# Two-layer relational graph convolution with residual and layer norm: semaphores split by engine, PSUM laid out one bank per use at a time, residual input, index staging and register-held waits reworked

A Trainium2 kernel in raw Bass, reviewed for correctness before it was run.

## The reference

~~~python
import numpy as np
import jax
import jax.numpy as jnp
def _softmax(x, axis=-1):
    return jax.nn.softmax(x, axis=axis)
def _gelu(x):
    return jax.nn.gelu(x, approximate=True)
def _silu(x):
    return jax.nn.silu(x)
def _sigmoid(x):
    return jax.nn.sigmoid(x)
def _layernorm(x, axis=-1, eps=1e-05):
    m = jnp.mean(x, axis=axis, keepdims=True)
    v = jnp.var(x, axis=axis, keepdims=True)
    return (x - m) / jnp.sqrt(v + eps)
def _scatter_add(tgt, idx, src, axis=0):
    return tgt.at[idx].add(src)
def _segment_sum(src, seg, n):
    return jax.ops.segment_sum(src, seg, n)
kernel_name = 'mk_gnn_resnorm_d1_gnn_r8_d672a9'
def setup_inputs(seed: int=0):
    np.random.seed(seed)
    _w = jnp.asarray
    def _rec_inputs():
        import jax
        import jax.numpy as jnp
        _gk = jax.random.key(seed)
        x = -8.776e-05 + 1 * jax.random.normal(jax.random.fold_in(_gk, 1), (2500, 256), jnp.float32)
        src = jax.random.randint(jax.random.fold_in(_gk, 2), (80000,), 0, 2500, jnp.int32)
        dst = jnp.minimum((2500 * jax.random.uniform(jax.random.fold_in(_gk, 3), (80000,)) ** 2.0).astype(jnp.int32), 19999)
        _o = jnp.argsort(dst, stable=True)
        src = src[_o]
        dst = dst[_o]
        edge_type_8 = jax.random.randint(jax.random.fold_in(_gk, 12), (80000,), 0, 8, jnp.int32)
        return (x, src, dst, edge_type_8)
    x, src, dst, edge_type_8 = _rec_inputs()
    def _L0_gnn_setup():
        import jax, jax.numpy as jnp
        import numpy as np
        N_NODES = 2500
        N_EDGES = 40000
        D = 256
        R = 8
        def _xavier(key, shape):
            fan_in, fan_out = (shape[-2], shape[-1])
            bound = float(np.sqrt(6.0 / (fan_in + fan_out)))
            return jax.random.uniform(key, shape, jnp.float32, -bound, bound)
        def _rgcn_layer(x, W, self_w, b, src, dst, edge_type, num_nodes):
            xW = jnp.einsum('ni,rio->rno', x, W)
            msg = xW[edge_type, src]
            agg = jax.ops.segment_sum(msg, dst, num_segments=num_nodes)
            return agg + x @ self_w + b
        key = jax.random.key(seed)
        ks = jax.random.split(key, 10)
        x = jax.random.normal(ks[0], (N_NODES, D), jnp.float32)
        edge_index = jax.random.randint(ks[1], (2, N_EDGES), 0, N_NODES)
        edge_type = jax.random.randint(ks[2], (N_EDGES,), 0, R)
        W1 = _xavier(ks[3], (R, D, D))
        self_w1 = _xavier(ks[4], (D, D))
        b1 = jnp.zeros((D,), jnp.float32)
        W2 = _xavier(ks[5], (R, D, D))
        self_w2 = _xavier(ks[6], (D, D))
        b2 = jnp.zeros((D,), jnp.float32)
        return {'x': x, 'W1': W1, 'self_w1': self_w1, 'b1': b1, 'W2': W2, 'self_w2': self_w2, 'b2': b2, 'edge_index': edge_index, 'edge_type': edge_type}
    _L0_gnn_all = _L0_gnn_setup()
    _L0_gnn_in = {k: v for k, v in _L0_gnn_all.items() if k in ('W1', 'self_w1', 'b1', 'W2', 'self_w2', 'b2')}
    del _L0_gnn_all
    return {'x': x, 'src': src, 'dst': dst, 'edge_type_8': edge_type_8, 'L0_gnn_W1': _L0_gnn_in['W1'], 'L0_gnn_self_w1': _L0_gnn_in['self_w1'], 'L0_gnn_b1': _L0_gnn_in['b1'], 'L0_gnn_W2': _L0_gnn_in['W2'], 'L0_gnn_self_w2': _L0_gnn_in['self_w2'], 'L0_gnn_b2': _L0_gnn_in['b2']}
def reference(x, src, dst, edge_type_8, L0_gnn_W1, L0_gnn_self_w1, L0_gnn_b1, L0_gnn_W2, L0_gnn_self_w2, L0_gnn_b2):
    import jax
    import jax.numpy as jnp
    def _L0_gnn_ref(x, W1, self_w1, b1, W2, self_w2, b2, edge_index, edge_type):
        import jax, jax.numpy as jnp
        import numpy as np
        N_NODES = 2500
        N_EDGES = 40000
        D = 256
        R = 8
        def _xavier(key, shape):
            fan_in, fan_out = (shape[-2], shape[-1])
            bound = float(np.sqrt(6.0 / (fan_in + fan_out)))
            return jax.random.uniform(key, shape, jnp.float32, -bound, bound)
        def _rgcn_layer(x, W, self_w, b, src, dst, edge_type, num_nodes):
            xW = jnp.einsum('ni,rio->rno', x, W)
            msg = xW[edge_type, src]
            agg = jax.ops.segment_sum(msg, dst, num_segments=num_nodes)
            return agg + x @ self_w + b
        src, dst = (edge_index[0], edge_index[1])
        h = _rgcn_layer(x, W1, self_w1, b1, src, dst, edge_type, N_NODES)
        h = jax.nn.relu(h)
        out = _rgcn_layer(h, W2, self_w2, b2, src, dst, edge_type, N_NODES)
        return out
    edge_index = jnp.stack([src, dst])
    x = _layernorm(x + _L0_gnn_ref(x, L0_gnn_W1, L0_gnn_self_w1, L0_gnn_b1, L0_gnn_W2, L0_gnn_self_w2, L0_gnn_b2, edge_index, edge_type_8), axis=-1)
    return x
_drawn_inputs = setup_inputs
def setup_inputs(seed=0):
    import zlib
    import numpy as np
    out = dict(_drawn_inputs(seed))
    spreads = {'L0_gnn_b1': (0.0, 0.37), 'L0_gnn_b2': (0.0, 0.8)}
    factors = {}
    for name, (base, spread) in spreads.items():
        noise = np.random.default_rng([zlib.crc32(name.encode()), seed]).standard_normal(out[name].shape)
        drawn = base * np.exp(spread * noise) if base else spread * noise
        out[name] = jnp.asarray(drawn.astype(out[name].dtype))
    for name, factor in factors.items():
        out[name] = (out[name] * factor).astype(out[name].dtype)
    return out
~~~

## The kernel before

This version failed with a semaphore race:

~~~text
SemaphoreRace: Pool (I-131) waits for semaphore $102 s_const >= 1, which can be met by Pool (I-127) (incremented it to 1) and also by DVE (I-1693) (incremented it to 2): on hardware the wait may pass after either.
~~~

~~~python
from contextlib import ExitStack
import concourse.bass as bass
from concourse import mybir
F32 = mybir.dt.float32
I32 = mybir.dt.int32
U32 = mybir.dt.uint32
ALU = mybir.AluOpType
ACT = mybir.ActivationFunctionType
AX = mybir.AxisListType
def gnn_resnorm(nc, x, src, dst, edge_type, w1, self_w1, b1, w2, self_w2, b2, out):
    N, D = x.shape
    E = src.shape[0]
    R = w1.shape[0]
    P = 128
    HALVES = D // P
    TILES = E // P
    SPAN = P // R
    COLS = SPAN * R
    NODES = 125
    NT = N // NODES
    NC = NODES * R
    LP = 125
    LT = TILES // LP
    RING = 12
    BODY = 2 * RING
    LOOPS = TILES // BODY
    REST = TILES - LOOPS * BODY
    LISTED = TILES - REST + RING
    OH = 4
    PIECES = 6
    MARGIN = 6
    EPS = 1e-5
    ACC = (N + SPAN) * R
    assert HALVES == 2 and TILES * P == E and NT * NODES == N and LP * LT == TILES
    assert REST == 1 and COLS == P and RING // 2 == PIECES
    with ExitStack() as ctx:
        def sb(name, shape, dt):
            return ctx.enter_context(nc.sbuf_tensor(name, shape, dt))
        def ps(name, shape, dt=F32):
            return ctx.enter_context(nc.psum_tensor(name, shape, dt))
        def sem(name):
            return ctx.enter_context(nc.semaphore(name))
        sums = sb("sums", [P, HALVES, ACC], F32)
        weights = sb("weights", [P, R + 1, HALVES, D], F32)
        rows = sb("rows", [P, RING, D], F32)
        onehot = sb("onehot", [P, OH, COLS], F32)
        packed = sb("packed", [P, HALVES, R, NODES], F32)
        own = sb("own", [NODES, D], F32)
        own_t = sb("own_t", [P, HALVES, NODES], F32)
        result = sb("result", [NODES, D], F32)
        src_col = sb("src_col", [P, LISTED], mybir.dt.uint16)
        key_col = sb("key_col", [P, LISTED], mybir.dt.uint16)
        src_now = sb("src_now", [P, 2, RING], U32)
        key_now = sb("key_now", [P, 2, RING], F32)
        ident = sb("ident", [P, P], F32)
        offset_row = sb("offset_row", [1, TILES + 7], I32)
        bias = sb("bias", [1, D], F32)
        ones = sb("ones", [1, P], F32)
        zero = sb("zero", [P, 1], F32)
        scalars_row = sb("scalars_row", [1, 32], I32)
        shift = sb("shift", [P, 1], F32)
        row_sum = sb("row_sum", [NODES, NT], F32)
        neg_mean = sb("neg_mean", [NODES, NT], F32)
        square_sum = sb("square_sum", [NODES, NT], F32)
        spread = sb("spread", [NODES, NT], F32)
        src_list = rows[0:LP, 0:5, :].rearrange("p a b -> p (a b)")[:, 0:LT * P].bitcast(I32)
        dst_list = rows[0:LP, 3:6, :].rearrange("p a b -> p (a b)")[:, 0:LT * P].bitcast(I32)
        typ_list = rows[0:LP, 6:9, :].rearrange("p a b -> p (a b)")[:, 0:LT * P].bitcast(I32)
        src_f = rows[0:LP, 9:12, :].rearrange("p a b -> p (a b)")[:, 0:LT * P]
        scratch = packed.rearrange("p a b c -> p (a b c)")
        key_f = scratch[0:LP, 0:LT * P]
        least = scratch[0:LP, 640:645]
        most = scratch[0:LP, 648:653]
        offset_f = scratch[0:LP, 656:661].bitcast(I32)
        width = scratch[0:LP, 664:669]
        widest = scratch[0:LP, 672:673]
        limit = scratch[0:NT, 680:681]
        last_f = scratch[0:NT, 681:682]
        offsets_nt = own.rearrange("p a -> p a")
        tile_no = scratch[0:NT, 704:704 + TILES]
        offsets_nt = scratch[0:NT, 1332:1332 + TILES].bitcast(I32)
        reach = rows[0:NT, 0:3, :].rearrange("p a b -> p (a b)")[:, 0:TILES]
        iota_sb = result[0:1, 0:1]
        product = [ps(f"product{i}", [P, HALVES, COLS]) for i in range(OH)]
        ps_out = ps("ps_out", [NODES, D])
        ps_own = ps("ps_own", [P, HALVES, NODES])
        ps_iota = ps("ps_iota", [P, COLS])
        ps_prep = ps("ps_prep", [P, 512])
        hidden = nc.dram_tensor("hidden", (N, D), F32).ap()
        offset_dram = nc.dram_tensor("offset_dram", (1, TILES), I32).ap()
        s_lists = sem("s_lists")
        s_small = sem("s_small")
        s_const = sem("s_const")
        s_prep = sem("s_prep")
        s_prep_mm = sem("s_prep_mm")
        s_prep_out = sem("s_prep_out")
        s_off_st = sem("s_off_st")
        s_off_ld = sem("s_off_ld")
        s_last = sem("s_last")
        s_tables = sem("s_tables")
        s_tables_end = sem("s_tables_end")
        s_scalars = sem("s_scalars")
        s_iota = sem("s_iota")
        staged = sem("staged")
        keyed = sem("keyed")
        landed = [sem(f"landed{j}") for j in range(RING)]
        hot = sem("hot")
        multiplied = sem("multiplied")
        added = sem("added")
        weights_in = sem("weights_in")
        own_in = sem("own_in")
        own_turned = sem("own_turned")
        own_t_ready = sem("own_t_ready")
        packed_ready = sem("packed_ready")
        cleared = sem("cleared")
        transformed = sem("transformed")
        result_ready = sem("result_ready")
        hidden_out = sem("hidden_out")
        stat = sem("stat")
        x_staged = sem("x_staged")
        x_landed = sem("x_landed")
        x_hot = sem("x_hot")
        x_multiplied = sem("x_multiplied")
        x_dve = sem("x_dve")
        s_var = sem("s_var")
        s_sd = sem("s_sd")
        s_rstd = sem("s_rstd")
        s_norm_a = sem("s_norm_a")
        s_norm_v = sem("s_norm_v")
        s_out = sem("s_out")
        block = ctx.enter_context(nc.Block())
        LAST, PASSES = 0, NT
        M0, A0 = RING, OH
        def rows_before(layer, j):
            return layer * (LOOPS * 2 + (1 if j < REST else 0)) * 16
        @block.sync
        def _(sp):
            sp.dma_start(dst_list, dst.rearrange("(p e) -> p e", p=LP)).then_inc(s_lists, 16)
            sp.dma_start(src_list, src.rearrange("(p e) -> p e", p=LP)).then_inc(s_lists, 16)
            sp.dma_start(typ_list, edge_type.rearrange("(p e) -> p e", p=LP)).then_inc(s_lists, 16)
            sp.wait_ge(s_prep, 2)
            sp.dma_start(offset_dram.rearrange("a (p t) -> (a p) t", p=LP), offset_f).then_inc(s_off_st, 16)
            sp.wait_ge(s_off_st, 16)
            sp.dma_start(offset_row[:, 0:TILES], offset_dram).then_inc(s_off_ld, 16)
            sp.dma_start(offsets_nt, offset_dram.broadcast_to((NT, TILES))).then_inc(s_off_ld, 16)
            for layer, (w, sw, b, table) in enumerate(((w1, self_w1, b1, x), (w2, self_w2, b2, hidden))):
                if layer:
                    sp.wait_ge(transformed, layer * NT)
                for r in range(R):
                    sp.dma_start(weights[:, r, :, :], w[r].rearrange("(h p) o -> p h o", p=P)).then_inc(weights_in, 16)
                sp.dma_start(weights[:, R, :, :], sw.rearrange("(h p) o -> p h o", p=P)).then_inc(weights_in, 16)
                sp.dma_start(bias[:, :], b.rearrange("(a o) -> a o", a=1)).then_inc(weights_in, 16)
                if layer:
                    sp.wait_ge(hidden_out, 16 * NT)
                with sp.Fori(0, NT) as n:
                    sp.wait_ge(transformed, n + layer * NT)
                    sp.dma_start(own[:, :], table[bass.ds(n * NODES, NODES), :]).then_inc(own_in, 16)
                    if layer == 0:
                        sp.wait_ge(result_ready, n + 1)
                        sp.dma_start(hidden[bass.ds(n * NODES, NODES), :], result[:, :]).then_inc(hidden_out, 16)
            normal = sums[:, 0, 0:N * R].rearrange("p (n c) -> p n c", n=NT)[:, :, 0:D]
            out_v = out.rearrange("(n p) d -> p n d", p=NODES)
            cut = NODES // 16 * 16
            for half, done in ((0, s_norm_v), (1, s_norm_a)):
                sp.wait_ge(done, NT // 2)
                a, z = half * NT // 2, (half + 1) * NT // 2
                sp.dma_start(out_v[0:cut, a:z, :], normal[0:cut, a:z, :]).then_inc(s_out, 16)
                sp.dma_start(out_v[cut:NODES, a:z, :], normal[cut:NODES, a:z, :]).then_inc(s_out, 16)
            sp.wait_ge(s_out, 64)
        @block.gpsimd
        def _(pool):
            pool.memset(ident[:, :], 0.0).then_inc(s_const, 1)
            pool.wait_ge(s_const, 1)
            pool.affine_select(out=ident[:, :], in_=ident[:, :], compare_op=ALU.not_equal, fill=1.0,
                               base=0, pattern=[[-1, P]], channel_multiplier=1).then_inc(s_const, 1)
            pool.iota(onehot[:, 0, :], [[1, COLS]], base=0, channel_multiplier=0,
                      allow_small_or_imprecise_dtypes=True).then_inc(s_iota, 1)
            pool.iota(tile_no, [[1, TILES]], base=1, channel_multiplier=0,
                      allow_small_or_imprecise_dtypes=True).then_inc(s_last, 1)
            pool.iota(limit, [[1, 1]], base=NC, channel_multiplier=NC,
                      allow_small_or_imprecise_dtypes=True).then_inc(s_last, 1)
            def gather(table, buf, index):
                return pool.indirect_dma_start(out=rows[:, buf, :], out_offset=None, in_=table,
                                               in_offset=bass.IndirectOffsetOnAxis(ap=index, axis=0))
            pool.wait_ge(s_scalars, 2)
            passes = pool.value_load(scalars_row[0:1, PASSES:PASSES + 1], min_val=0, max_val=N // SPAN + 1)
            for layer, table in enumerate((x, hidden)):
                if layer:
                    pool.wait_ge(hidden_out, 16 * NT)
                with pool.If(passes > 0):
                    with pool.Fori(0, passes):
                        with pool.Fori(0, TILES):
                            pool.wait_ge(x_staged, 1)
                            pool.sem_clear(x_staged)
                            gather(table, 0, src_now[:, 0, 0:1]).then_inc(x_landed, 16)
                with pool.Fori(0, LOOPS) as c:
                    for j in range(BODY):
                        if j % RING == 0:
                            pool.wait_ge(staged, 2 * c + (layer * (2 * LOOPS + 1) + j // RING + 1))
                        pool.wait_ge(s_scalars, 2)
                        pool.wait_ge(multiplied, BODY * c + (M0 + layer * TILES + j - RING + 1))
                        gather(table, j % RING, src_now[:, j // RING, j % RING:j % RING + 1]).then_inc(landed[j % RING], 16)
                pool.wait_ge(staged, (layer + 1) * (2 * LOOPS + 1))
                pool.wait_ge(multiplied, M0 + layer * TILES + TILES - RING)
                gather(table, 0, src_now[:, 0, 0:1]).then_inc(landed[0], 16)
        @block.tensor
        def _(pe):
            pe.nop().then_inc(multiplied, M0)
            pe.wait_ge(s_const, 2)
            for k, lst in enumerate((key_f, src_f)):
                pe.wait_ge(s_prep, 3 + k)
                for i in range(LT):
                    g = LT * k + i
                    if g >= 4:
                        pe.wait_ge(s_tables, g - 3)
                    pe.transpose(ps_prep[:, (g % 4) * P:(g % 4) * P + LP], lst[:, i * P:(i + 1) * P],
                                 ident[0:LP, 0:LP]).then_inc(s_prep_mm, 1)
            pe.wait_ge(s_prep, 5)
            pe.transpose(product[0][0:1, 0, 0:LP], widest, ident[0:LP, 0:LP]).then_inc(s_prep_mm, 1)
            pe.wait_ge(s_prep, 7)
            pe.transpose(product[1][0:1, 0, 0:NT], last_f, ident[0:NT, 0:NT]).then_inc(s_prep_mm, 1)
            pe.wait_ge(s_scalars, 2)
            passes = pe.value_load(scalars_row[0:1, PASSES:PASSES + 1], min_val=0, max_val=N // SPAN + 1)
            node = pe.alloc_register("node")
            last = pe.alloc_register("last")
            def piece(layer, k):
                n = pe.snap(node, min_val=0, max_val=NT - 1)
                if k == 0:
                    if layer == 0:
                        pe.wait_ge(weights_in, 16 * (R + 2))
                    else:
                        pe.wait_ge(weights_in, 32 * (R + 2))
                    pe.wait_ge(own_in, 16 * n + 16 * (layer * NT + 1))
                    for h in range(HALVES):
                        mm = pe.transpose(ps_own[:, h, :], own[:, h * P:(h + 1) * P], ident[0:NODES, 0:NODES])
                    mm.then_inc(own_turned, 1)
                    pe.wait_ge(result_ready, n + layer * NT)
                    pe.matmul(ps_out[:, :], ones[0:1, 0:NODES], bias[:, :], start=True, stop=False)
                    pe.wait_ge(packed_ready, n + (layer * NT + 1))
                parts = [(h, r) for r in range(R) for h in range(HALVES)]
                cuts = [0, 1, 4, 7, 10, 13, 16]
                for h, r in parts[cuts[k]:cuts[k + 1]]:
                    pe.matmul(ps_out[:, :], packed[:, h, r, :], weights[:, r, h, :], start=False, stop=False)
                if k == PIECES - 1:
                    if layer:
                        pe.matmul(ps_out[:, :], ident[0:NODES, 0:NODES], own[:, :], start=False, stop=False)
                    pe.wait_ge(own_t_ready, n + (layer * NT + 1))
                    for h in range(HALVES):
                        mm = pe.matmul(ps_out[:, :], own_t[:, h, :], weights[:, R, h, :],
                                       start=False, stop=(h == HALVES - 1))
                    mm.then_inc(transformed, 1)
            def multiply(layer, t, buf, oh, hot_need, landed_need, added_need):
                pe.wait_ge(hot, hot_need)
                pe.wait_ge(landed[buf], landed_need)
                pe.wait_ge(added, added_need)
                for h in range(HALVES):
                    mm = pe.matmul(product[oh][:, h, :], rows[:, buf, h * P:(h + 1) * P], onehot[:, oh, :],
                                   start=True, stop=True)
                mm.then_inc(multiplied, 1)
            for layer in range(2):
                with pe.If(passes > 0):
                    with pe.Fori(0, passes):
                        with pe.Fori(0, TILES):
                            pe.wait_ge(x_hot, 1)
                            pe.sem_clear(x_hot)
                            pe.wait_ge(x_landed, 16)
                            pe.sem_clear(x_landed)
                            for h in range(HALVES):
                                mm = pe.matmul(product[0][:, h, :], rows[:, 0, h * P:(h + 1) * P],
                                               onehot[:, 0, :], start=True, stop=True)
                            mm.then_inc(x_multiplied, 1)
                pe.reg_mov(node, 0)
                pe.reg_load(last, scalars_row[0:1, LAST:LAST + 1])
                with pe.Fori(0, LOOPS) as c:
                    for j in range(BODY):
                        t0 = layer * TILES + j
                        multiply(layer, None, j % RING, j % OH,
                                 BODY * c + (t0 + 1),
                                 32 * c + (rows_before(layer, j % RING) + 16 * (j // RING + 1)),
                                 BODY * c + (A0 + t0 + 1 - OH))
                        if j % 2 == 1:
                            q, k = j // RING, (j % RING) // 2
                            done = BODY * c + RING * q
                            with pe.If(pe.snap(last, min_val=0, max_val=TILES) + MARGIN <= done):
                                piece(layer, k)
                                if k == PIECES - 1:
                                    pe.reg_add(node, node, 1)
                                    pe.reg_load(last, scalars_row[0:1, bass.ds(pe.snap(node, min_val=0, max_val=NT - 1), 1)])
                multiply(layer, None, 0, (LOOPS * BODY) % OH, (layer + 1) * TILES,
                         rows_before(layer + 1, 0), A0 + (layer + 1) * TILES - OH)
                with pe.Fori(pe.snap(node, min_val=0, max_val=NT - 1), NT) as m:
                    pe.reg_mov(node, m)
                    for k in range(PIECES):
                        piece(layer, k)
        @block.scalar
        def _(act):
            act.wait_ge(s_const, 3)
            act.activation(sums[:, 0, :], zero[:, 0:1].broadcast_to((P, ACC)), ACT.Copy).then_inc(cleared, 1)
            act.wait_ge(s_scalars, 2)
            for layer in range(2):
                with act.Fori(0, NT) as n:
                    final = act.value_load(scalars_row[0:1, bass.ds(n, 1)], min_val=0, max_val=TILES)
                    act.wait_ge(s_scalars, 2)
                    act.wait_ge(added, final + (A0 + layer * TILES))
                    act.wait_ge(transformed, n + layer * NT)
                    act.activation(packed[:, :, :, :],
                                   sums[:, :, bass.ds(n * NC, NC)].rearrange("p h (m r) -> p h r m", r=R),
                                   ACT.Copy).then_inc(packed_ready, 1)
                    if layer == 0:
                        act.wait_ge(s_scalars, 2)
                        act.wait_ge(packed_ready, n + 1)
                        act.activation(sums[:, :, bass.ds(n * NC, NC)],
                                       zero[:, None, 0:1].broadcast_to((P, HALVES, NC)), ACT.Copy).then_inc(cleared, 1)
                    act.wait_ge(own_turned, n + (layer * NT + 1))
                    act.activation(own_t[:, :, :], ps_own[:, :, :], ACT.Copy).then_inc(own_t_ready, 1)
                    act.wait_ge(s_scalars, 2)
                    act.wait_ge(transformed, n + (layer * NT + 1))
                    if layer == 0:
                        act.wait_ge(hidden_out, 16 * n)
                        act.activation(result[:, :], ps_out[:, :], ACT.Relu).then_inc(result_ready, 1)
                    else:
                        act.activation(sums[0:NODES, 0, bass.ds(n * NC, D)], ps_out[:, :], ACT.Identity,
                                       accum_out=row_sum[:, bass.ds(n, 1)]).then_inc(stat, 1)
                        act.wait_ge(s_scalars, 2)
                        act.wait_ge(stat, 2 * n + 1)
                        act.activation(neg_mean[:, bass.ds(n, 1)], row_sum[:, bass.ds(n, 1)], ACT.Copy,
                                       scale=-1.0 / D).then_inc(stat, 1)
                        act.wait_ge(s_scalars, 2)
                        act.wait_ge(stat, 2 * n + 2)
                        act.activation(result[:, :], ps_out[:, :], ACT.Square, bias=neg_mean[:, bass.ds(n, 1)],
                                       accum_out=square_sum[:, bass.ds(n, 1)]).then_inc(result_ready, 1)
            act.wait_ge(s_var, 1)
            act.activation(spread[:, :], spread[:, :], ACT.Sqrt).then_inc(s_sd, 1)
            act.wait_ge(s_rstd, 2)
            for n in range(NT // 2, NT):
                y = sums[0:NODES, 0, n * NC:n * NC + D]
                act.activation(y, y, ACT.Identity, bias=row_sum[:, n:n + 1],
                               scale=spread[:, n:n + 1]).then_inc(s_norm_a, 1)
        @block.vector
        def _(dve):
            dve.memset(zero[:, :], 0.0).then_inc(s_const, 1)
            dve.memset(ones[:, :], 1.0).then_inc(added, A0)
            dve.memset(src_col[:, TILES:LISTED], 0).then_inc(s_tables_end, 1)
            dve.memset(key_col[:, TILES:LISTED], 0).then_inc(s_tables_end, 1)
            dve.wait_ge(s_lists, 48)
            lists = dst_list.rearrange("p (t e) -> p t e", t=LT)
            dve.tensor_reduce(least, lists, AX.X, ALU.min).then_inc(s_prep, 1)
            dve.wait_ge(s_prep, 1)
            dve.tensor_scalar(offset_f, least, float(R), None, ALU.mult).then_inc(s_prep, 1)
            for i in range(LT):
                e = slice(i * P, (i + 1) * P)
                op = dve.tensor_scalar(key_f[:, e], dst_list[:, e], least[:, i:i + 1], float(R), ALU.subtract, ALU.mult)
            op.then_inc(s_prep_out, 1)
            dve.wait_ge(s_prep_out, 1)
            dve.tensor_tensor(key_f, key_f, typ_list, ALU.add).then_inc(s_prep, 1)
            dve.tensor_copy(src_f, src_list).then_inc(s_prep, 1)
            dve.tensor_reduce(most, lists, AX.X, ALU.max).then_inc(s_prep_out, 1)
            dve.wait_ge(s_prep_out, 2)
            dve.tensor_tensor(width, most, least, ALU.subtract).then_inc(s_prep_out, 1)
            dve.wait_ge(s_prep_out, 3)
            dve.tensor_reduce(widest, width, AX.X, ALU.max).then_inc(s_prep, 1)
            for k, table in enumerate((key_col, src_col)):
                cols = table[:, 0:TILES].rearrange("p (q i) -> p i q", i=LT)
                for i in range(LT):
                    g = LT * k + i
                    dve.wait_ge(s_prep_mm, g + 1)
                    dve.tensor_copy(cols[:, i, :], ps_prep[:, (g % 4) * P:(g % 4) * P + LP]).then_inc(s_tables, 1)
            dve.wait_ge(s_iota, 1)
            dve.tensor_copy(ps_iota[:, :], onehot[:, 0, :]).then_inc(s_iota, 1)
            dve.wait_ge(s_prep_mm, 2 * LT + 1)
            dve.tensor_reduce(scalars_row[0:1, PASSES + 1:PASSES + 2], product[0][0:1, 0, 0:LP], AX.X,
                              ALU.max).then_inc(s_prep, 1)
            dve.wait_ge(s_prep, 6)
            dve.tensor_scalar(scalars_row[0:1, PASSES:PASSES + 1], scalars_row[0:1, PASSES + 1:PASSES + 2],
                              SPAN.bit_length() - 1, None, ALU.logical_shift_right).then_inc(s_scalars, 1)
            dve.wait_ge(s_off_ld, 32)
            dve.wait_ge(s_last, 2)
            dve.scalar_tensor_tensor(out=reach, in0=offsets_nt, scalar=limit, in1=tile_no,
                                     op0=ALU.is_lt, op1=ALU.mult).then_inc(s_last, 1)
            dve.wait_ge(s_last, 3)
            dve.tensor_reduce(last_f, reach, AX.X, ALU.max).then_inc(s_prep, 1)
            dve.wait_ge(s_prep_mm, 2 * LT + 2)
            dve.tensor_copy(scalars_row[0:1, LAST:LAST + NT], product[1][0:1, 0, 0:NT]).then_inc(s_scalars, 1)
            dve.memset(sums[:, 1, :], 0.0).then_inc(cleared, 1)
            dve.wait_ge(s_tables, 2 * LT)
            dve.wait_ge(s_tables_end, 2)
            dve.wait_ge(s_iota, 2)
            dve.wait_ge(s_scalars, 2)
            passes = dve.value_load(scalars_row[0:1, PASSES:PASSES + 1], min_val=0, max_val=N // SPAN + 1)
            def stage(column, buf):
                dve.tensor_copy(src_now[:, buf, :], src_col[:, bass.ds(column, RING)]).then_inc(staged, 1)
                dve.tensor_copy(key_now[:, buf, :], key_col[:, bass.ds(column, RING)]).then_inc(keyed, 1)
            def make_onehot(oh, key):
                return dve.tensor_scalar(onehot[:, oh, :], ps_iota[:, :], key, None, ALU.is_equal)
            def add(product_buf, offset):
                part = sums[:, :, bass.ds(offset, COLS)]
                return dve.tensor_tensor(part, part, product[product_buf][:, :, :], ALU.add)
            at = dve.alloc_register("at")
            offs = [dve.alloc_register(f"offset{j}") for j in range(BODY)]
            for layer in range(2):
                T0 = layer * TILES
                dve.wait_ge(cleared, 2 if layer == 0 else 2 + NT)
                with dve.If(passes > 0):
                    dve.memset(shift[:, :], 0.0).then_inc(x_dve, 1)
                    dve.wait_ge(x_dve, 1)
                    dve.sem_clear(x_dve)
                    with dve.Fori(0, passes) as p:
                        dve.tensor_scalar(shift[:, :], shift[:, :], float(COLS), None, ALU.add).then_inc(x_dve, 1)
                        dve.wait_ge(x_dve, 1)
                        dve.sem_clear(x_dve)
                        with dve.Fori(0, TILES) as t:
                            dve.tensor_copy(src_now[:, 0, 0:1], src_col[:, bass.ds(t, 1)]).then_inc(x_staged, 1)
                            dve.tensor_copy(key_now[:, 0, 0:1], key_col[:, bass.ds(t, 1)]).then_inc(x_dve, 1)
                            dve.wait_ge(x_dve, 1)
                            dve.sem_clear(x_dve)
                            dve.tensor_scalar(onehot[:, 0, :], ps_iota[:, :], shift[:, 0:1], key_now[:, 0, 0:1],
                                              ALU.add, ALU.is_equal).then_inc(x_hot, 1)
                            base = dve.value_load(offset_row[0:1, bass.ds(t, 1)], min_val=0, max_val=N * R)
                            dve.reg_alu(at, dve.to_reg(base + (p + 1) * COLS), N * R, ALU.min)
                            dve.wait_ge(x_multiplied, 1)
                            dve.sem_clear(x_multiplied)
                            add(0, dve.snap(at, min_val=0, max_val=N * R)).then_inc(x_dve, 1)
                            dve.wait_ge(x_dve, 1)
                            dve.sem_clear(x_dve)
                stage(0, 0)
                with dve.Fori(0, LOOPS) as c:
                    dve.reg_load(offs, offset_row[0:1, bass.ds(c * BODY, BODY)])
                    for j in range(BODY + 2):
                        if j < BODY:
                            if j == 0:
                                stage(c * BODY + RING, 1)
                            if j == RING:
                                stage(c * BODY + BODY, 0)
                            if j % RING == 0:
                                dve.wait_ge(keyed, 2 * c + (layer * (2 * LOOPS + 1) + j // RING + 1))
                            dve.wait_ge(multiplied, BODY * c + (M0 + T0 + j - OH + 1))
                            make_onehot(j % OH, key_now[:, j // RING, j % RING:j % RING + 1]).then_inc(hot, 1)
                        if j >= 2:
                            i = j - 2
                            dve.wait_ge(multiplied, BODY * c + (M0 + T0 + i + 1))
                            dve.wait_ge(added, BODY * c + (A0 + T0 + i))
                            add(i % OH, dve.snap(offs[i], min_val=0, max_val=N * R)).then_inc(added, 1)
                dve.wait_ge(keyed, (layer + 1) * (2 * LOOPS + 1))
                make_onehot((TILES - 1) % OH, key_now[:, 0, 0:1]).then_inc(hot, 1)
                last_offset = dve.value_load(offset_row[0:1, TILES - 1:TILES], min_val=0, max_val=N * R)
                dve.wait_ge(multiplied, M0 + T0 + TILES)
                dve.wait_ge(added, A0 + T0 + TILES - 1)
                add((TILES - 1) % OH, last_offset).then_inc(added, 1)
            dve.wait_ge(result_ready, 2 * NT)
            dve.tensor_scalar(spread[:, :], square_sum[:, :], 1.0 / D, EPS, ALU.mult, ALU.add).then_inc(s_var, 1)
            dve.wait_ge(s_sd, 1)
            dve.reciprocal(spread[:, :], spread[:, :]).then_inc(s_rstd, 1)
            dve.wait_ge(s_rstd, 1)
            dve.tensor_tensor(row_sum[:, :], neg_mean[:, :], spread[:, :], ALU.mult).then_inc(s_rstd, 1)
            for n in range(NT // 2):
                y = sums[0:NODES, 0, n * NC:n * NC + D]
                dve.tensor_scalar(y, y, neg_mean[:, n:n + 1], spread[:, n:n + 1], ALU.add,
                                  ALU.mult).then_inc(s_norm_v, 1)
_INS = ['x', 'src', 'dst', 'edge_type_8', 'L0_gnn_W1', 'L0_gnn_self_w1', 'L0_gnn_b1', 'L0_gnn_W2', 'L0_gnn_self_w2', 'L0_gnn_b2']
def kernel(**inputs):
    import numpy as _np
    import concourse.bacc as _bacc
    from concourse import mybir as _mybir
    from concourse.bass_utils import run_bass_kernel_spmd as _run
    nc = _bacc.Bacc("TRN2", target_bir_lowering=False, num_devices=1)
    arrays, args = {}, []
    for name in _INS:
        a = _np.ascontiguousarray(inputs[name])
        arrays[f"in_{name}_dram"] = a
        args.append(nc.dram_tensor(f"in_{name}_dram", a.shape, _mybir.dt.from_np(a.dtype), kind="ExternalInput").ap())
    args.append(nc.dram_tensor("out_dram", tuple(inputs['x'].shape), _mybir.dt.float32, kind="ExternalOutput").ap())
    gnn_resnorm(nc, *args)
    r = _run(nc, [arrays], core_ids=[0])
    return r.results[0]["out_dram"]
~~~

## The change

The kernel gathers source rows in tiles of 128 sorted edges, sums them per (node, relation) with one-hot matmuls into an SBUF accumulator, and multiplies finished 125-node blocks by the relation weights while later tiles still run. This revision gives each semaphore a single kind of producer, so that a wait can be met by one sequence of increments only. It gives each PSUM use a 2 KiB bank that no other use holds at the same time, loads the original `x` rows into `result` as the layer-1 residual, and refills the first half of the index ring only after its last reader is done. Register-valued waits are computed into `need` before the wait pair.

~~~diff
--- before.py
+++ after.py
@@ -75,18 +75,18 @@
         width = scratch[0:LP, 664:669]
         widest = scratch[0:LP, 672:673]
         limit = scratch[0:NT, 680:681]
         last_f = scratch[0:NT, 681:682]
-        offsets_nt = own.rearrange("p a -> p a")
         tile_no = scratch[0:NT, 704:704 + TILES]
         offsets_nt = scratch[0:NT, 1332:1332 + TILES].bitcast(I32)
         reach = rows[0:NT, 0:3, :].rearrange("p a b -> p (a b)")[:, 0:TILES]
-        iota_sb = result[0:1, 0:1]
-        product = [ps(f"product{i}", [P, HALVES, COLS]) for i in range(OH)]
-        ps_out = ps("ps_out", [NODES, D])
-        ps_own = ps("ps_own", [P, HALVES, NODES])
-        ps_iota = ps("ps_iota", [P, COLS])
-        ps_prep = ps("ps_prep", [P, 512])
+        banks = [ps(f"bank{i}", [P, 512]) for i in range(OH + 4)]
+        product = [banks[i][:, 0:D].rearrange("p (h c) -> p h c", h=HALVES) for i in range(OH)]
+        ps_out = banks[OH][0:NODES, 0:D]
+        ps_own = banks[OH + 1][:, 0:HALVES * NODES].rearrange("p (h c) -> p h c", h=HALVES)
+        ps_iota = banks[OH + 2][:, 0:COLS]
+        ps_widest = banks[OH + 3][0:1, 0:LP]
+        ps_last = banks[OH][0:1, 0:NT]
         hidden = nc.dram_tensor("hidden", (N, D), F32).ap()
         offset_dram = nc.dram_tensor("offset_dram", (1, TILES), I32).ap()
         s_lists = sem("s_lists")
         s_small = sem("s_small")
@@ -100,16 +100,21 @@
         s_tables = sem("s_tables")
         s_tables_end = sem("s_tables_end")
         s_scalars = sem("s_scalars")
         s_iota = sem("s_iota")
+        s_iota_ps = sem("s_iota_ps")
+        s_zero = sem("s_zero")
+        s_reach = sem("s_reach")
+        cleared_here = sem("cleared_here")
         staged = sem("staged")
         keyed = sem("keyed")
         landed = [sem(f"landed{j}") for j in range(RING)]
         hot = sem("hot")
         multiplied = sem("multiplied")
         added = sem("added")
         weights_in = sem("weights_in")
         own_in = sem("own_in")
+        residual_in = sem("residual_in")
         own_turned = sem("own_turned")
         own_t_ready = sem("own_t_ready")
         packed_ready = sem("packed_ready")
         cleared = sem("cleared")
@@ -154,8 +159,10 @@
                     sp.wait_ge(hidden_out, 16 * NT)
                 with sp.Fori(0, NT) as n:
                     sp.wait_ge(transformed, n + layer * NT)
                     sp.dma_start(own[:, :], table[bass.ds(n * NODES, NODES), :]).then_inc(own_in, 16)
+                    if layer == 1:
+                        sp.dma_start(result[:, :], x[bass.ds(n * NODES, NODES), :]).then_inc(residual_in, 16)
                     if layer == 0:
                         sp.wait_ge(result_ready, n + 1)
                         sp.dma_start(hidden[bass.ds(n * NODES, NODES), :], result[:, :]).then_inc(hidden_out, 16)
             normal = sums[:, 0, 0:N * R].rearrange("p (n c) -> p n c", n=NT)[:, :, 0:D]
@@ -183,8 +190,9 @@
                 return pool.indirect_dma_start(out=rows[:, buf, :], out_offset=None, in_=table,
                                                in_offset=bass.IndirectOffsetOnAxis(ap=index, axis=0))
             pool.wait_ge(s_scalars, 2)
             passes = pool.value_load(scalars_row[0:1, PASSES:PASSES + 1], min_val=0, max_val=N // SPAN + 1)
+            need = pool.alloc_register("need")
             for layer, table in enumerate((x, hidden)):
                 if layer:
                     pool.wait_ge(hidden_out, 16 * NT)
                 with pool.If(passes > 0):
@@ -196,10 +204,11 @@
                 with pool.Fori(0, LOOPS) as c:
                     for j in range(BODY):
                         if j % RING == 0:
                             pool.wait_ge(staged, 2 * c + (layer * (2 * LOOPS + 1) + j // RING + 1))
+                        pool.reg_mov(need, BODY * c + (M0 + layer * TILES + j - RING + 1))
                         pool.wait_ge(s_scalars, 2)
-                        pool.wait_ge(multiplied, BODY * c + (M0 + layer * TILES + j - RING + 1))
+                        pool.wait_ge(multiplied, need)
                         gather(table, j % RING, src_now[:, j // RING, j % RING:j % RING + 1]).then_inc(landed[j % RING], 16)
                 pool.wait_ge(staged, (layer + 1) * (2 * LOOPS + 1))
                 pool.wait_ge(multiplied, M0 + layer * TILES + TILES - RING)
                 gather(table, 0, src_now[:, 0, 0:1]).then_inc(landed[0], 16)
@@ -210,16 +219,16 @@
             for k, lst in enumerate((key_f, src_f)):
                 pe.wait_ge(s_prep, 3 + k)
                 for i in range(LT):
                     g = LT * k + i
-                    if g >= 4:
-                        pe.wait_ge(s_tables, g - 3)
-                    pe.transpose(ps_prep[:, (g % 4) * P:(g % 4) * P + LP], lst[:, i * P:(i + 1) * P],
+                    if g >= OH:
+                        pe.wait_ge(s_tables, g - OH + 1)
+                    pe.transpose(banks[g % OH][:, 0:LP], lst[:, i * P:(i + 1) * P],
                                  ident[0:LP, 0:LP]).then_inc(s_prep_mm, 1)
             pe.wait_ge(s_prep, 5)
-            pe.transpose(product[0][0:1, 0, 0:LP], widest, ident[0:LP, 0:LP]).then_inc(s_prep_mm, 1)
+            pe.transpose(ps_widest, widest, ident[0:LP, 0:LP]).then_inc(s_prep_mm, 1)
             pe.wait_ge(s_prep, 7)
-            pe.transpose(product[1][0:1, 0, 0:NT], last_f, ident[0:NT, 0:NT]).then_inc(s_prep_mm, 1)
+            pe.transpose(ps_last, last_f, ident[0:NT, 0:NT]).then_inc(s_prep_mm, 1)
             pe.wait_ge(s_scalars, 2)
             passes = pe.value_load(scalars_row[0:1, PASSES:PASSES + 1], min_val=0, max_val=N // SPAN + 1)
             node = pe.alloc_register("node")
             last = pe.alloc_register("last")
@@ -242,9 +251,10 @@
                 for h, r in parts[cuts[k]:cuts[k + 1]]:
                     pe.matmul(ps_out[:, :], packed[:, h, r, :], weights[:, r, h, :], start=False, stop=False)
                 if k == PIECES - 1:
                     if layer:
-                        pe.matmul(ps_out[:, :], ident[0:NODES, 0:NODES], own[:, :], start=False, stop=False)
+                        pe.wait_ge(residual_in, 16 * n + 16)
+                        pe.matmul(ps_out[:, :], ident[0:NODES, 0:NODES], result[:, :], start=False, stop=False)
                     pe.wait_ge(own_t_ready, n + (layer * NT + 1))
                     for h in range(HALVES):
                         mm = pe.matmul(ps_out[:, :], own_t[:, h, :], weights[:, R, h, :],
                                        start=False, stop=(h == HALVES - 1))
@@ -293,42 +303,48 @@
                     for k in range(PIECES):
                         piece(layer, k)
         @block.scalar
         def _(act):
-            act.wait_ge(s_const, 3)
+            act.wait_ge(s_zero, 1)
             act.activation(sums[:, 0, :], zero[:, 0:1].broadcast_to((P, ACC)), ACT.Copy).then_inc(cleared, 1)
             act.wait_ge(s_scalars, 2)
+            need = act.alloc_register("need")
             for layer in range(2):
                 with act.Fori(0, NT) as n:
                     final = act.value_load(scalars_row[0:1, bass.ds(n, 1)], min_val=0, max_val=TILES)
+                    act.reg_mov(need, final + (A0 + layer * TILES))
                     act.wait_ge(s_scalars, 2)
-                    act.wait_ge(added, final + (A0 + layer * TILES))
+                    act.wait_ge(added, need)
                     act.wait_ge(transformed, n + layer * NT)
                     act.activation(packed[:, :, :, :],
                                    sums[:, :, bass.ds(n * NC, NC)].rearrange("p h (m r) -> p h r m", r=R),
                                    ACT.Copy).then_inc(packed_ready, 1)
                     if layer == 0:
+                        act.reg_mov(need, n + 1)
                         act.wait_ge(s_scalars, 2)
-                        act.wait_ge(packed_ready, n + 1)
+                        act.wait_ge(packed_ready, need)
                         act.activation(sums[:, :, bass.ds(n * NC, NC)],
                                        zero[:, None, 0:1].broadcast_to((P, HALVES, NC)), ACT.Copy).then_inc(cleared, 1)
                     act.wait_ge(own_turned, n + (layer * NT + 1))
                     act.activation(own_t[:, :, :], ps_own[:, :, :], ACT.Copy).then_inc(own_t_ready, 1)
+                    act.reg_mov(need, n + (layer * NT + 1))
                     act.wait_ge(s_scalars, 2)
-                    act.wait_ge(transformed, n + (layer * NT + 1))
+                    act.wait_ge(transformed, need)
                     if layer == 0:
                         act.wait_ge(hidden_out, 16 * n)
                         act.activation(result[:, :], ps_out[:, :], ACT.Relu).then_inc(result_ready, 1)
                     else:
                         act.activation(sums[0:NODES, 0, bass.ds(n * NC, D)], ps_out[:, :], ACT.Identity,
                                        accum_out=row_sum[:, bass.ds(n, 1)]).then_inc(stat, 1)
+                        act.reg_mov(need, 2 * n + 1)
                         act.wait_ge(s_scalars, 2)
-                        act.wait_ge(stat, 2 * n + 1)
+                        act.wait_ge(stat, need)
                         act.activation(neg_mean[:, bass.ds(n, 1)], row_sum[:, bass.ds(n, 1)], ACT.Copy,
                                        scale=-1.0 / D).then_inc(stat, 1)
+                        act.reg_mov(need, 2 * n + 2)
                         act.wait_ge(s_scalars, 2)
-                        act.wait_ge(stat, 2 * n + 2)
-                        act.activation(result[:, :], ps_out[:, :], ACT.Square, bias=neg_mean[:, bass.ds(n, 1)],
+                        act.wait_ge(stat, need)
+                        act.activation(ps_out[:, :], ps_out[:, :], ACT.Square, bias=neg_mean[:, bass.ds(n, 1)],
                                        accum_out=square_sum[:, bass.ds(n, 1)]).then_inc(result_ready, 1)
             act.wait_ge(s_var, 1)
             act.activation(spread[:, :], spread[:, :], ACT.Sqrt).then_inc(s_sd, 1)
             act.wait_ge(s_rstd, 2)
@@ -337,9 +353,9 @@
                 act.activation(y, y, ACT.Identity, bias=row_sum[:, n:n + 1],
                                scale=spread[:, n:n + 1]).then_inc(s_norm_a, 1)
         @block.vector
         def _(dve):
-            dve.memset(zero[:, :], 0.0).then_inc(s_const, 1)
+            dve.memset(zero[:, :], 0.0).then_inc(s_zero, 1)
             dve.memset(ones[:, :], 1.0).then_inc(added, A0)
             dve.memset(src_col[:, TILES:LISTED], 0).then_inc(s_tables_end, 1)
             dve.memset(key_col[:, TILES:LISTED], 0).then_inc(s_tables_end, 1)
             dve.wait_ge(s_lists, 48)
@@ -363,29 +379,29 @@
                 cols = table[:, 0:TILES].rearrange("p (q i) -> p i q", i=LT)
                 for i in range(LT):
                     g = LT * k + i
                     dve.wait_ge(s_prep_mm, g + 1)
-                    dve.tensor_copy(cols[:, i, :], ps_prep[:, (g % 4) * P:(g % 4) * P + LP]).then_inc(s_tables, 1)
+                    dve.tensor_copy(cols[:, i, :], banks[g % OH][:, 0:LP]).then_inc(s_tables, 1)
             dve.wait_ge(s_iota, 1)
-            dve.tensor_copy(ps_iota[:, :], onehot[:, 0, :]).then_inc(s_iota, 1)
+            dve.tensor_copy(ps_iota[:, :], onehot[:, 0, :]).then_inc(s_iota_ps, 1)
             dve.wait_ge(s_prep_mm, 2 * LT + 1)
-            dve.tensor_reduce(scalars_row[0:1, PASSES + 1:PASSES + 2], product[0][0:1, 0, 0:LP], AX.X,
+            dve.tensor_reduce(scalars_row[0:1, PASSES + 1:PASSES + 2], ps_widest, AX.X,
                               ALU.max).then_inc(s_prep, 1)
             dve.wait_ge(s_prep, 6)
             dve.tensor_scalar(scalars_row[0:1, PASSES:PASSES + 1], scalars_row[0:1, PASSES + 1:PASSES + 2],
                               SPAN.bit_length() - 1, None, ALU.logical_shift_right).then_inc(s_scalars, 1)
             dve.wait_ge(s_off_ld, 32)
             dve.wait_ge(s_last, 2)
             dve.scalar_tensor_tensor(out=reach, in0=offsets_nt, scalar=limit, in1=tile_no,
-                                     op0=ALU.is_lt, op1=ALU.mult).then_inc(s_last, 1)
-            dve.wait_ge(s_last, 3)
+                                     op0=ALU.is_lt, op1=ALU.mult).then_inc(s_reach, 1)
+            dve.wait_ge(s_reach, 1)
             dve.tensor_reduce(last_f, reach, AX.X, ALU.max).then_inc(s_prep, 1)
             dve.wait_ge(s_prep_mm, 2 * LT + 2)
-            dve.tensor_copy(scalars_row[0:1, LAST:LAST + NT], product[1][0:1, 0, 0:NT]).then_inc(s_scalars, 1)
-            dve.memset(sums[:, 1, :], 0.0).then_inc(cleared, 1)
+            dve.tensor_copy(scalars_row[0:1, LAST:LAST + NT], ps_last).then_inc(s_scalars, 1)
+            dve.memset(sums[:, 1, :], 0.0).then_inc(cleared_here, 1)
             dve.wait_ge(s_tables, 2 * LT)
             dve.wait_ge(s_tables_end, 2)
-            dve.wait_ge(s_iota, 2)
+            dve.wait_ge(s_iota_ps, 1)
             dve.wait_ge(s_scalars, 2)
             passes = dve.value_load(scalars_row[0:1, PASSES:PASSES + 1], min_val=0, max_val=N // SPAN + 1)
             def stage(column, buf):
                 dve.tensor_copy(src_now[:, buf, :], src_col[:, bass.ds(column, RING)]).then_inc(staged, 1)
@@ -398,9 +414,10 @@
             at = dve.alloc_register("at")
             offs = [dve.alloc_register(f"offset{j}") for j in range(BODY)]
             for layer in range(2):
                 T0 = layer * TILES
-                dve.wait_ge(cleared, 2 if layer == 0 else 2 + NT)
+                dve.wait_ge(cleared_here, 1)
+                dve.wait_ge(cleared, 1 if layer == 0 else 1 + NT)
                 with dve.If(passes > 0):
                     dve.memset(shift[:, :], 0.0).then_inc(x_dve, 1)
                     dve.wait_ge(x_dve, 1)
                     dve.sem_clear(x_dve)
@@ -428,10 +445,8 @@
                     for j in range(BODY + 2):
                         if j < BODY:
                             if j == 0:
                                 stage(c * BODY + RING, 1)
-                            if j == RING:
-                                stage(c * BODY + BODY, 0)
                             if j % RING == 0:
                                 dve.wait_ge(keyed, 2 * c + (layer * (2 * LOOPS + 1) + j // RING + 1))
                             dve.wait_ge(multiplied, BODY * c + (M0 + T0 + j - OH + 1))
                             make_onehot(j % OH, key_now[:, j // RING, j % RING:j % RING + 1]).then_inc(hot, 1)
@@ -439,8 +454,10 @@
                             i = j - 2
                             dve.wait_ge(multiplied, BODY * c + (M0 + T0 + i + 1))
                             dve.wait_ge(added, BODY * c + (A0 + T0 + i))
                             add(i % OH, dve.snap(offs[i], min_val=0, max_val=N * R)).then_inc(added, 1)
+                            if i == RING - 1:
+                                stage(c * BODY + BODY, 0)
                 dve.wait_ge(keyed, (layer + 1) * (2 * LOOPS + 1))
                 make_onehot((TILES - 1) % OH, key_now[:, 0, 0:1]).then_inc(hot, 1)
                 last_offset = dve.value_load(offset_row[0:1, TILES - 1:TILES], min_val=0, max_val=N * R)
                 dve.wait_ge(multiplied, M0 + T0 + TILES)
~~~

## The check

The check is the build for the chip, then a run in the instruction-level simulator with its race detector on. The run must end, and the outputs must be finite and agree with the reference within bounds. The ways it can end:

A. it passes
B. a data race: two accesses to the same memory (SBUF, PSUM or DRAM) that nothing orders, a PSUM bank conflict among them
C. a semaphore race: a wait that different increments can meet, or an increment or clear that is not ordered with a wait and can change what the wait sees
D. deadlock or hang: instructions wait on each other for ever, whether the build finds the cycle, the simulator stops, or the run times out
E. NaN or inf turns up in an output or on the way
F. wrong values: finite, but they differ from the reference by more than the check allows
G. a read of memory that was never written or still holds another tile's data, or an access out of bounds
H. the build refuses the kernel: no space, an operand or instruction that the hardware rules do not allow, or a check of the builder such as low-precision accumulation
I. the chip stops the program with an error

## The review, before the run

Sizes: TILES=625, LOOPS=26, REST=1, NT=20, NC=1000, ACC=20128.

**Semaphores.**
- `s_const` now has only the two Pool increments. `s_zero`, `s_iota_ps`, `s_reach` and `cleared_here` take the DVE ones.
- `s_prep` is DVE only: least, offset, key, src, widest, passes and last give 7, and the waits at 1 to 7 match.
- `cleared` is ACT only: 1 initial plus 20, against `1 + NT`.
- Groups of DMAs on one semaphore are waited for in full: `s_lists` 48, `s_off_ld` 32, `weights_in` 160 and 320, `s_out` 64.
- `own_in`, `residual_in`, `hidden_out` and each `landed[j]` have one DMA in flight at a time.

**Counts.**
- `staged` and `keyed` get 1+2·26=53 per layer, which the final waits ask for.
- `landed[0]` gets 53·16 per layer, equal to `rows_before(layer + 1, 0)`.
- `multiplied` starts at 12, so Pool's first wait is 1 and its twelfth is 12.
- `added` starts at 4, and PE's tile j needs tile j-4 added.

**Index ring.** `stage(c * BODY + BODY, 0)` now follows the add of i=11. By then DVE has waited for tile 11 to be multiplied. PE had waited for `hot` and `landed` of tiles 0 to 11, so neither a one-hot nor a gather still reads half 0. Half 1 is refilled at j=0, after tile 23 of the trip before. The last slice is 624:636, and LISTED is 636.

**Layer boundary.** 625 is odd against OH and RING, so tile 624 and layer 1's first tile both use slot 0.
- The `added` and `multiplied` waits alone would not cover this.
- For `product[0]`, the add of tile 624 reaches ACT's `added` wait for block 19, then `cleared` 21, DVE, and `hot`.
- For `rows[0]`, Pool waits for `hidden_out` 320, which follows PE's last multiply.

**PSUM.** Eight banks fill 16 KiB exactly.
- Products 0–3 go between PE and DVE through `multiplied` and `added`.
- Bank 4 (`ps_out`) goes through `transformed` and `result_ready`. Its early use as `ps_last` ends before `s_scalars` 2.
- Bank 5 goes through `own_turned` and `own_t_ready`. Bank 6 is DVE only. Bank 7 is used once.
- No other accumulation group opens in bank 4 while `ps_out` accumulates. Per the Trainium skill's PSUM page, a `first_mm` clears bits in its own bank only, so interleaved products are harmless.

**Accumulator.** ACT reads and clears block n after `added` reaches `last`. Later tiles start at or above NC·(n+1), so DVE and ACT touch disjoint columns. The largest offset is 19992, and 19992+128 is below ACC.

**Residual.** `result` is loaded after `transformed` n+20 and read under `residual_in` 16n+16. ACT's Square now writes `ps_out` in place, and PE's next bias matmul waits for its `result_ready`. The residual is now `x`, as the reference has it, not `hidden`.

**Deadlock.** `last + 6 <= done` means PE has multiplied past `last` when a piece starts, so DVE can finish the adds ACT needs. The last block has last=625 and the largest `done` is 612, so `node` never reaches 20 inside the loop.

**Prep aliases.** `reach` lies over `src_list`, but DVE has waited for PE's transposes, which follow the copy. All `scratch` readers finish before `s_scalars` 2, which ACT waits for before it writes `packed`.

**Numerics.** Keys and indices are small exact integers. A tile at the sparse end spans about 8 nodes, so `passes` is 0. Mean, centred squares, eps and the two scaling forms agree with the reference.

**Least trust.** The new `reg_mov(need, expression)` and the raw register in `wait_ge(multiplied, need)`, on Pool and ACT.
- If the builder refuses the form, the build stops.
- If a rewritten register were read stale, Pool would overwrite rows too early, or ACT would wait for `packed_ready` at a tile count.
- `pe.reg_mov(node, m)` with a loop variable already got through the build, which speaks for the form.

Next come same-engine hazards that rest on in-order completion, such as the key loop where only the last operation increments.

A 0.58, B 0.13, C 0.08, D 0.07, E 0.01, F 0.04, G 0.02, H 0.06, I 0.01

Forecast: A.

## The result

The version passed the check.

## Why

The only run shown before this one stopped on `s_const`. Pool's `pool.wait_ge(s_const, 1)` could be met by Pool's own memset or by DVE's memset of `zero`. The DVE memset now ends in `.then_inc(s_zero, 1)`, ACT waits `act.wait_ge(s_zero, 1)`, and `s_const` holds Pool increments only. The earlier report decides that one point. The rest below is read from the code, and each slip named is not run.

**Other split semaphores.** `cleared` used to be raised by both ACT and DVE. DVE's memset now raises `cleared_here`, so `cleared` counts ACT alone: 1 first clear plus 20 block clears, against `1 if layer == 0 else 1 + NT`.

**Index ring.** `stage(c * BODY + BODY, 0)` now follows the add of i = 11. That add waited for `BODY * c + (M0 + T0 + i + 1)`, so tiles 0 to 11 of the trip had been multiplied and their gathers had read `src_now`. In the old place, at j = 12, the last add had been i = 9, so gathers 10 and 11 could still be reading the half being refilled. Half 1 is refilled at j = 0, after the add of i = 23 of the trip before.

**PSUM.** Eight banks of [128, 512] fp32 fill 16 KiB. The old `ps_prep` was one 2 KiB tensor. PE could transpose into one quarter while DVE copied another, because the wait on `s_tables` let PE run ahead. By the Trainium skill's page "PSUM — Partial Sum Buffer", that is a collision. `banks[g % OH]` with `pe.wait_ge(s_tables, g - OH + 1)` gives each transpose its own bank and holds it until the copy is done.

**Residual.** Layer 1 now loads `x` into `result`. The load follows `transformed` n + 20, after PE has read the previous block, and PE waits `16 * n + 16`. Square therefore can no longer write `result`. It writes `ps_out` in place, and the next bias matmul waits for `result_ready`. The old matmul added `own`, which holds `hidden` in layer 1, where the reference adds `x`.

**Layer boundary.** 625 tiles leave tile 624 in slot 0, where layer 1 also begins.
- PE's `added` wait there is 4 + 625 + 1 − 4 = 626, but tile 624's add gives 629. What holds is longer: ACT's wait on `added` for block 19 asks 625 + 4 = 629, ACT then raises `cleared` to 21, DVE waits for that, and only then makes the one-hot that raises `hot`.
- Pool's first wait is 626 of 637. `pool.wait_ge(hidden_out, 16 * NT)` covers it.

By those two counts alone, slot 0 could be written early. Other waits cover it as well: PE's on `packed_ready` 20 for block 19, and Pool's on `staged` 54, which DVE raises after its wait for `multiplied` 637.

**Progress.** Inside the tile loop a piece starts only when `last + 6 <= done`, so DVE's adds for that block need no more from PE. Block 19 has `last` 625 and `done` reaches 612, so it is left to the final loop.

**Not settled.** No run leaves out one edit, so it is unknown which besides `s_zero` the check needed, and whether the `need` registers replaced a form that would have failed. A sparse tile spans about 8 nodes, so the `passes` branch was probably never entered. Its correctness is not shown by this pass.

## On a chip

For inputs other than those run, the pass leaves open the accuracy of the final `ACT.Sqrt`, which the Trainium skill's page "ScalarE: Activation LUTs" says is fitted to a loose error budget. It also leaves open real timing: the key loop signals only its last operation, and that page set warns that same-engine order alone does not make a read after a write safe, though here the reader waits on the last operation's semaphore. No chip run is shown.

## The review in hindsight

The review was right. It did not stop at the renamed semaphores but carried the counts through the layer boundary, noting that "The `added` and `multiplied` waits alone would not cover this" and then finding the longer chain through `cleared`, `hot` and `hidden_out`. Together with the trip-by-trip reading of the ring refill, that closed the likeliest data races.

One support was thin. For the `need` registers it leaned on `pe.reg_mov(node, m)`, which moves a bare loop variable. The new code moves expressions such as `BODY * c + (...)`, and then passes a rewritten register straight to `wait_ge`, which the earlier version never did. `dve.to_reg(base + (p + 1) * COLS)` was the closer precedent for the expression. For the register in the wait there was none, and the review rightly kept it as the place of least trust.

## What to carry to other kernels

When a tool reports a wait that increments of two engines can meet, list every semaphore's producers and split the others that are mixed where different increments can meet a wait, then recount the waits. When a tile count is not a multiple of the ring, check the last tile of one phase against the first of the next: the steady-state wait can fall short, and another chain must cover it. In PSUM, count by bank and not by address, since the skill's PSUM page says two engines at disjoint columns of one bank, in the same 32-partition quadrant at the same time, still collide.
